# A change to a kernel

A Trainium2 kernel in raw Bass. Each change is traced through the code before it is run; then its result is given, and at the end why.

## The inputs

From the reference program:

~~~python
kernel_name = 'mk_macaron_d1_jaxref_r4_be4fd2'
~~~

The reference program's inputs, by name, type and shape:

~~~text
L0_attn_x: float32 [2, 4096, 256]
L0_attn_Wq: float32 [256, 256]
L0_attn_Wk: float32 [256, 256]
L0_attn_Wv: float32 [256, 256]
L0_attn_Wb: float32 [256, 4]
L0_attn_conv_q_w: float32 [256, 1, 4]
L0_attn_conv_k_w: float32 [256, 1, 4]
L0_attn_conv_v_w: float32 [256, 1, 4]
L0_attn_rms_w: float32 [64]
L0_attn_Wo: float32 [256, 256]
L0_ffn_gate_w: float32 [256, 8]
L0_ffn_w1: float32 [8, 256, 128]
L0_ffn_w2: float32 [8, 128, 256]
L0_ffn_w3: float32 [8, 256, 128]
~~~

## The kernel

This version passes the check below. Parts that the changes do not touch are left out, as marked.

~~~python
from contextlib import ExitStack
import concourse.bass as bass
from concourse import mybir
ACT = mybir.ActivationFunctionType
ALU = mybir.AluOpType
AX = mybir.AxisListType
F32 = mybir.dt.float32
F32R = mybir.dt.float32r
F16 = mybir.dt.float16
I32 = mybir.dt.int32
B, L, D = 2, 4096, 256
EPS = 1e-5
ROW = 264
NSB = 8
NHB = 2 * NSB
GROUPS = [[[0], [1], [2, 3], [4, 5], [6, 7]],
          [[0, 1], [2, 3], [4, 5], [6], [7]]]
NTM, TM = 16, 39
COST = {
    "z": 0.165, "ab": 0.107, "y": 0.43, "htr": 0.107, "gpm": 0.18, "kqs": 0.32, "tr": 0.1, "sm": 0.11, "pt": 0.07, "otr": 0.16,
    "vtr": 0.165, "wo": 0.58, "tok": 0.055, "lgm": 0.055, "rk": 0.05, "am": 0.035, "m21": 0.055, "ktr": 0.11, "prepp": 0.2,
    "nb": 0.07, "ab2": 0.16, "act": 0.52, "bt": 0.16, "gd": 0.16, "hi": 0.31, "hth": 0.26, "kt": 0.26, "mb": 0.16, "mba": 0.26, "o2": 0.52,
    "oev": 0.48, "oth": 0.48, "prepa": 0.78, "sa": 0.25, "sl": 0.2, "sqs": 0.52, "ssa": 0.26, "t0": 0.57, "yc": 0.48, "xna": 0.49,
    "cv": 0.66, "h": 0.26, "htl": 0.33, "lan": 0.3, "lge": 0.16, "ln": 0.25, "lo": 0.33, "mbv": 0.33, "ms": 0.34, "on": 0.6, "otl": 0.6,
    "pm": 0.33, "prep": 0.4, "r": 0.17, "r2": 0.33, "res": 0.66, "scal": 0.09, "ssv": 0.33, "sv": 0.26, "vt": 0.6,
    "halo": 0.2, "kap": 2.9, "lanz": 0.9, "lop": 0.62, "mbd": 0.7, "rs": 0.96, "rso": 1.6, "zero": 0.3, "const": 0.2,
}
class Sem:
    def __init__(self, handle, name):
        self.handle, self.name, self.count, self.owner, self.times = handle, name, 0, None, {0: 0.0}
    def now(self):
        return (self, self.count)
class Queue:
    moving = 0.0
    def __init__(self, name, cost, late):
        self.late = late
        self.name, self.cost, self.ops, self.reached, self.clock = name, cost, [], {}, 0.0
    def wait(self, *tokens):
        for sem, val in tokens:
            self.clock = max(self.clock, sem.times[val])
            if self.reached.get(sem, 0) < val:
                self.reached[sem] = val
                self.ops.append((None, sem, val))
    def op(self, fn, sem, cost=None, inc=1):
        if inc == 1:
            assert sem.owner in (None, self.name)
            sem.owner = self.name
        self.clock += COST.get(sem.name, self.cost) if cost is None else cost
        sem.count += inc
        sem.times[sem.count] = self.clock + self.late
        self.ops.append((fn, sem, inc))
        return (sem, sem.count)
    def dma(self, fn, sem, hold=0.73, cost=None, lead=0.65, tail=0.95):
        tok = self.op(fn, sem, cost, 16)
        Queue.moving = max(Queue.moving, self.clock + lead) + hold
        sem.times[sem.count] = Queue.moving + tail
        return tok
    def turn(self, fn, sem, hold, cost):
        return self.dma(fn, sem, hold, cost, 0.15)
    def run(self, eng):
        for fn, sem, val in self.ops:
            if fn is None:
                eng.wait_ge(sem.handle, val)
            else:
                ins = fn(eng)
                if sem is not None:
                    ins.then_inc(sem.handle, val)
class Banks:
    def __init__(self):
        self.free, self.kept = [], {}
    def give(self, bank, *read):
        for key, (b, tokens) in self.kept.items():
            if b is bank:
                tokens[key] = read
                del self.kept[key]
                return
        self.free.append((bank, read))
    def keep(self, bank, key, tokens):
        for i, (b, read) in enumerate(self.free):
            if b is bank:
                del self.free[i]
                tokens[key] = read
                return
        self.kept[key] = (bank, tokens)
class Work:
    def __init__(self, tokens, banks):
        self.tokens, self.banks, self.live = tokens, banks, []
    def go(self, strand, slack=0.0):
        self.live.append([strand, slack, next(strand)])
    def found(self, deps):
# ... lines 91 to 105 left out
    def run(self):
        while self.live:
# ... lines 108 to 120 left out
            if best is None:
                raise RuntimeError(f"no step can go on: {[(s[0].__name__, [d for d in s[2][1] if d and isinstance(d[0], str) and d not in self.tokens]) for s in self.live]}")
            _, s, toks = best
            eng = s[2][0]
            eng.wait(*toks)
            try:
                s[2] = s[0].send(self.banks.free.pop(0)[0] if len(s[2]) > 2 else None)
            except StopIteration:
                self.live.remove(s)
class Region:
    def __init__(self, tensor, size):
        self.t, self.size, self.off = tensor, size, 0
    def take(self, shape, dt=F32):
        n = 1
        for s in shape[1:]:
            n *= s
        words = (n * (2 if dt == F16 else 4) + 3) // 4
        words = (words + 7) // 8 * 8
        a = self.t[:, self.off:self.off + words]
        self.off += words
        assert self.off <= self.size, (self.off, self.size)
        if dt != F32:
            a = a.bitcast(dt)
        a = a[:, 0:n]
        if len(shape) > 2:
            names = " ".join(f"a{i}" for i in range(len(shape) - 1))
            a = a.rearrange(f"p ({names}) -> p {names}", **{f"a{i}": s for i, s in enumerate(shape[1:])})
        return a
def halves(group):
    return [h for s in group for h in (2 * s, 2 * s + 1)]
def group_of(ph, h):
    for g, grp in enumerate(GROUPS[ph]):
        if h // 2 in grp:
            return g, halves(grp).index(h)
def macaron(nc, x, Wq, Wk, Wv, Wb, cqw, ckw, cvw, rms_w, Wo, gate_w, w1, w2, w3, out):
    ctx = ExitStack()
    sems = {}
    def S(name):
        if name not in sems:
            sems[name] = Sem(ctx.enter_context(nc.semaphore(name)), name)
        return sems[name]
    dram = lambda name, shape, dt=F32: nc.dram_tensor(name, shape, dt, kind="Internal").ap()
    PE, AC, VE, PO, SP = (
        Queue(n, c, late) for n, c, late in (("pe", 0.1, 0.2), ("act", 0.3, 0.15), ("dve", 0.3, 0.13), ("pool", 1.04, 0.15), ("sp", 0.48, 0)))
    flat2 = lambda a: a.rearrange("p a b -> p (a b)")
    flat3 = lambda a: a.rearrange("p a b c -> p (a b c)")
    x1d, x2d = dram("x1d", [B, L, D]), dram("x2d", [B, L, D])
    XS = [dram(f"xs{i}", [TM * 128, ROW]) for i in range(4)]
    YD = [dram(f"yd{i}", [TM * 128, D]) for i in range(5)]
    w13d = [dram(f"w13d{i}", [128, 4096], F16) for i in range(2)]
    def region(name, words):
        return Region(ctx.enter_context(nc.sbuf_tensor(name, [128, words], F32)), words)
    ZC, ZR, ZX, ZY = region("zc", 6288), region("zr", 7480), region("zx", 23840), region("zy", 15520)
    bank_t = [ctx.enter_context(nc.psum_tensor(f"bk{i}", [128, 512], F32)) for i in range(4)]
    ZB = ctx.enter_context(nc.psum_tensor("zb", [128, 2, 512], F32))
    KQB = ctx.enter_context(nc.psum_tensor("kqb", [128, 512], F32))
    SBK = ctx.enter_context(nc.psum_tensor("sbk", [128, 512], F32))
    banks = Banks()
    kqb_b, sbk_b, zb_b = KQB[:, :], SBK[:, :], [ZB[:, b, :] for b in range(2)]
    for b in [t[:, :] for t in bank_t] + [kqb_b, sbk_b] + zb_b:
        banks.give(b)
    T = {}
    work = Work(T, banks)
    go = work.go
    BANK = True
    ident = ZC.take([128, 128])
    tri16 = ZC.take([128, 128], F16)
    ones16 = ZC.take([128, 128], F16)
    trilp = ZC.take([128, 64])
    bmask = ZC.take([128, 2, 32])
    hsel = ZC.take([128, 2])
    half = ZC.take([128, 2])
    iT = ZC.take([128, 40])
    rev8 = ZC.take([128, 8])
    tri9 = ZC.take([128, 9, 8])
    WA = [ZC.take([128, 2, 3, 256], F16) for _ in range(2)]
    WO = ZC.take([128, 2, 256])
    BW = [ZC.take([128, 2, 4], F16) for _ in range(2)]
    GW = [ZC.take([128, 2, 8], F16) for _ in range(2)]
    cw = ZC.take([128, 3, 2, 4])
    amax, scl, usc = (ZC.take([128, 8]) for _ in range(3))
    am8, ubh = (ZC.take([128, 1]) for _ in range(2))
    amd = ZC.take([128, 8])
    slot = [ZC.take([128, 2, NTM], I32) for _ in range(10)]
    tab = [ZC.take([128, 40], I32) for _ in range(10)]
    ett = [ZC.take([128, 40]) for _ in range(10)]
    xg = [ZC.take([128, 4, 256]) for _ in range(2)]
    zrow = ZC.take([128, ROW])
    rows = ZR.take([128, NTM, ROW])
    rows16 = rows.bitcast(F16)
    xT = [ZR.take([128, 4, 128], F16) for _ in range(4)]
    lg = [ZR.take([128, NTM, 8]) for _ in range(2)]
    RT = {n: ZR.take([128, NTM, 8]) for n in ("d", "oh1", "oh2", "x", "sl", "w")}
    RM = {n: ZR.take([128, NTM]) for n in ("m1", "r", "m2", "sum", "rc")}
    slotf = ZR.take([128, 2, NTM])
    mask = ZR.take([128, NTM + 1, 8], F16)
    cnt_i = ZR.take([128, 8], I32)
    tl8 = ZR.take([128, 8])
    ts9 = ZR.take([128, 9])
    ts9p = ZR.take([128, 9, 8])
    cmp7 = ZR.take([128, TM, 7])
    def norm_buffers(Z):
        return {"st": [Z.take([128, 6]) for _ in range(4)], "mv": [Z.take([128, 4, 2]) for _ in range(2)],
                "ve": [Z.take([128, 4]) for _ in range(2)], "rs": [Z.take([128, 4]) for _ in range(2)],
                "nb": [Z.take([128, 4]) for _ in range(2)], "xn": [Z.take([128, 256]) for _ in range(2)]}
    NB = {"r": norm_buffers(ZR)}
    def expert_buffers(Z):
        eb = {}
        eb["W13"] = [Z.take([128, 2, 8, 256], F16) for _ in range(2)]
        eb["W2"] = Z.take([128, 8, 256])
        eb["xe"] = [Z.take([128, 4, 256], F16) for _ in range(4)]
        eb["sr"] = [Z.take([128, TM, 8]) for _ in range(2)]
        eb["oneh"] = Z.take([128, TM, 8])
# ... lines 234 to 237 left out
        eb["ys"] = [Z.take([128, 4, 256]) for _ in range(2)]
        return eb
    EB = [expert_buffers(ZY)]
    ZY.off = 0
    EB.append(expert_buffers(ZX))
    zx_experts = ZX.off
    ZX.off = 0
    wst = ZX.take([128, 2, 8, 256])
    ast = ZX.take([128, 2, 4, 256])
    gst = ZX.take([128, 2, 8])
    bst = ZX.take([128, 2, 4])
    cwr = ZX.take([128, 3, 2, 4])
    rmc = ZX.take([128, 1])
    iota_i = ZX.take([128, 128], I32)
    iota_f = ZX.take([128, 128])
    onesrow = ZX.take([128, 128])
    ZX.off = 0
    KQ, Vt, PM, epr = ([None] * 4 for _ in range(4))
    def half_block(Z, i):
        KQ[i] = Z.take([128, 2, 2, 4, 2, 64])
        Vt[i] = Z.take([128, 2, 2, 256])
        PM[i] = Z.take([128, 4, 4, 64])
        epr[i] = Z.take([128, 4, 4])
    for i in (0, 1):
        half_block(ZX, i)
    NB["a"] = norm_buffers(ZX)
    xrow = [ZX.take([128, 512], F16) for _ in range(4)]
    xnT = [ZX.take([128, 4, 2, 272], F16) for _ in range(2)]
    tz = [ZX.take([128, 2, 256]) for _ in range(2)]
    sq = [ZX.take([128, 2, 256]) for _ in range(3)]
    Vc = [ZX.take([128, 2, 256]) for _ in range(2)]
    bet, kap, gam = (ZX.take([128, 4, 4]) for _ in range(3))
    ssk = ZX.take([128, 4, 4])
    gp = ZX.take([128, 8, 2, 2])
    gl = ZX.take([128, 32])
    Gd = ZX.take([128, 32, 32])
    Ll = ZX.take([128, 32, 32])
    Ml = ZX.take([128, 32, 32])
    tl = ZX.take([128, 256])
    assert ZX.off >= zx_experts
    Go = [ZX.take([128, 8, 4, 32]) for _ in range(2)]
    off = ZX.off
    Mx = ZX.take([128, 32, 32])
    MT = ZX.take([128, 32, 32])
    AB = ZX.take([128, 4, 32])
    MB = [ZX.take([128, 4, 64]) for _ in range(2)]
    xq = [ZX.t[:, off + 1024 * i:off + 1024 * i + 1024].rearrange("p (n d) -> p n d", n=4) for i in range(2)]
    for i in (2, 3):
        half_block(ZY, i)
    SS = ZY.take([128, 4, 128])
    Rb = [ZY.take([128, 4, 64]) for _ in range(2)]
    mB = ZY.take([128, 4, 128])
    KT = [ZY.take([128, 4, 64]) for _ in range(2)]
    Ot = [ZY.take([128, 2, 256]) for _ in range(2)]
    o2 = ZY.take([128, 2, 256])
    ms = ZY.take([128, 8])
    mse, rso = ([ZY.take([128, 8]) for _ in range(2)] for _ in range(2))
    oT = [ZY.take([128, 4, 128]) for _ in range(2)]
    xres = [ZY.take([128, 2, 256]) for _ in range(4)]
    def const(fn):
        PO.wait(S("const").now())
        return PO.op(fn, S("const"))
    const(lambda e: e.memset(zrow, 0.0))
    T["zrow",] = const(lambda e: e.memset(half[:, 1:2], -0.5))
    const(lambda e: e.memset(half[:, 0:1], 0.5))
    const(lambda e: e.iota(iota_i, [[1, 128]], base=0, channel_multiplier=-1))
    const(lambda e: e.tensor_copy(iota_f, iota_i))
    const(lambda e: e.tensor_scalar(ident, iota_f, 0.0, None, op0=ALU.is_equal))
    T["ident",] = const(lambda e: e.memset(onesrow, 1.0))
    def constants():
        yield PO, [("ident",)]
        const(lambda e: e.tensor_scalar(tri16, iota_f, 0.0, None, op0=ALU.is_gt))
        const(lambda e: e.memset(ones16, 1.0))
        for q in range(2):
            const(lambda e, q=q: e.tensor_scalar(
                trilp[64 * q:64 * q + 64, :], iota_f[64 * q:64 * q + 64, 64 * q:64 * q + 64], 0.0, None, op0=ALU.is_ge))
        const(lambda e: e.iota(iota_i[:, 0:40], [[1, 40]], base=0, channel_multiplier=0))
        const(lambda e: e.tensor_copy(iT, iota_i[:, 0:40]))
        t = const(lambda e: e.tensor_scalar(rev8, iT[:, 0:8], -1.0, 8.0, op0=ALU.mult, op1=ALU.add))
        VE.wait(t)
        T["tri9",] = VE.op(lambda e: e.tensor_tensor(
# ... lines 319 to 323 left out
        for q in range(2):
            T["const",] = const(lambda e, q=q: e.memset(hsel[64 * q:64 * q + 64, q:q + 1], 1.0))
        PO.wait(T["const",])
    def table():
        yield AC, [("zrow",)]
        T["table",] = AC.op(lambda e: e.activation(ubh, half[:, 1:2], ACT.Silu), S("table"))
    def loads():
# ... lines 331 to 353 left out
        for i in (2, 3):
            yield SP, [("o", 8 * i)]
            yield from zero_rows(i, 0, 39)
    def zero_rows(i, t0, t1):
        yield SP, [("zrow",)]
        T["zero", i, t0] = SP.dma(lambda e: e.dma_start(
            XS[i].rearrange("(t p) c -> p t c", p=128)[:, t0:t1, :], zrow.unsqueeze(1).to_broadcast([128, t1 - t0, ROW])), S(f"zero{i}{t0}"), 0.37 * (t1 - t0))
    def vprep(fn, *w):
        VE.wait(S("prep").now(), *w)
        return VE.op(fn, S("prep"))
    def aprep(fn, *w):
        AC.wait(*w)
        return AC.op(fn, S("prepa"))
    def scales(c0, c1):
        n = c1 - c0
        bk = yield PE, [S("prep").now(), ("ident",)], BANK
# ... lines 370 to 382 left out
        vprep(lambda e: e.tensor_scalar(ui, ai, float(10 << 23), None, op0=ALU.subtract))
    def split16(hi, lo, src, col, *w):
        yield AC, [S("prep").now(), *w]
        th = aprep(lambda e: e.activation(hi, src, ACT.Copy, scale=scl[:, col:col + 1]))
        yield VE, [th]
        T["split", col] = vprep(lambda e: e.scalar_tensor_tensor(lo, src, scl[:, col:col + 1], hi, op0=ALU.mult, op1=ALU.subtract))
# ... lines 389 to 401 left out
        for kk in range(2):
# ... lines 403 to 422 left out
    def save():
        eb = EB[0]
        yield SP, [("w13", 0), ("y", 40)]
        for i in range(2):
            T["wsave",] = SP.dma(lambda e, i=i: e.dma_start(w13d[i], flat3(eb["W13"][i])), S("wsave"), 2.9)
    NORM = {"r0": (VE, AC, VE), "r1": (AC, AC, PO), "a": (AC, AC, PO)}
    def norm(tag, n, src, toks, finish):
        nb = NB[tag]
        mv, ve, rs = (nb[k][n % 2] for k in ("mv", "ve", "rs"))
        yield VE, list(toks) + ([T["agg", tag]] if ("agg", tag) in T else [])
        for li in range(4):
            t = VE.op(lambda e, li=li: e.bn_stats(nb["st"][li], src[li]), S("ln"), 0.33)
        yield VE, [t] + ([("nf", tag, n - 2)] if n > 1 else [])
        for li in range(4):
            t = T["agg", tag] = VE.op(lambda e, li=li: e.bn_aggr(mv[:, li, :], nb["st"][li]), S("ln"), 0.1)
        yield VE, [t]
        t = VE.op(lambda e: e.tensor_scalar(ve, mv[:, :, 1], EPS, None, op0=ALU.add), S("ln"), 0.07)
        yield PO, [t, ("zrow",)]
        T["rs", tag, n] = PO.op(lambda e: e.tensor_tensor(rs, ve, half[:, 1:2].to_broadcast([128, 4]), op=ALU.pow), S("rs"))
        yield VE, [("rs", tag, n)]
        T["nb", tag, n] = VE.op(lambda e: e.scalar_tensor_tensor(nb["nb"][n % 2], mv[:, :, 0], -1.0, rs, op0=ALU.mult, op1=ALU.mult), S("nb"))
        for li in range(4):
            go(finish(li))
    def norm_rows(tag, n, li, src, hi, lo, free):
        nb = NB[tag]
        mv, rs = (nb[k][n % 2] for k in ("mv", "rs"))
        i = 4 * n + li
        xn = nb["xn"][i % 2]
        by_x, by_hi, by_lo = NORM[tag if tag == "a" else f"r{n // NHB}"]
        yield by_x, [("rs", tag, n), ("nb", tag, n)] + ([("row", tag, i - 2)] if i > 1 else [])
        if by_x is VE:
            tn = VE.op(lambda e: e.tensor_scalar(xn, src, mv[:, li, 0:1], rs[:, li:li + 1], op0=ALU.subtract, op1=ALU.mult), S("ln"), 0.32)
        else:
            tn = AC.op(lambda e: e.activation(xn, src, ACT.Identity, scale=rs[:, li:li + 1], bias=nb["nb"][n % 2][:, li:li + 1]), S("xna"))
        T.setdefault(("nf_", tag, n), []).append(tn)
        if len(T["nf_", tag, n]) == 4:
            T["nf", tag, n] = tuple(T["nf_", tag, n])
        yield by_hi, [tn] + free
        if by_hi is AC:
            th = AC.op(lambda e: e.activation(hi, xn, ACT.Copy), S("hi"))
        else:
            th = VE.op(lambda e: e.tensor_copy(hi, xn), S("hiv"), 0.2)
        yield by_lo, [th, tn] + free
        if by_lo is VE:
            to = VE.op(lambda e: e.tensor_tensor(lo, xn, hi, op=ALU.subtract), S("lo"))
        else:
            to = PO.op(lambda e: e.tensor_tensor(lo, xn, hi, op=ALU.subtract), S("lop"))
        T["row", tag, i] = (th, to)
    def xq_loads():
        for h in range(NHB):
            yield SP, [("nf", "r", h - 2)] if h > 1 else []
            for b in range(2):
                T["xq", h] = SP.dma(lambda e, h=h, b=b: e.dma_start(
                    xq[h % 2][:, b::2, :], x[b, 256 * h:256 * h + 256, :].rearrange("(j p) d -> p j d", p=128)), S(f"xq{h % 2}"))
    def route_front(ph, h, src, toks):
        n = NHB * ph + h
        g, q = group_of(ph, h)
        gn = 5 * ph + g
        def finish(li):
            i = 4 * (n % 4) + li
            z = (4 * n + li) % 4
            yield from norm_rows("r", n, li, src[li], rows16[:, i, 0:256], rows16[:, i, 256:512], [("scat", n - 4)] if n > 3 else [])
            yield SP, list(T["row", "r", 4 * n + li]) + ([("xT", n - 1)] if n else [])
            T["xTl", n, li] = SP.turn(lambda e: e.dma_start_transpose(xT[z], rows16[:, i, 0:512]), S(f"xT{z}"), 0.45, 1.18)
        yield from norm("r", n, src, toks, finish)
        go(route_logits(n, g, q, gn))
    def route_logits(n, g, q, gn):
        bk = yield PE, [("gate",)] + [("xTl", n, li) for li in range(4)], BANK
        for li in range(4):
            for j, (a, w) in enumerate(((0, 0), (2, 0), (0, 1))):
                for kk in range(2):
                    t = PE.op(lambda e, a=a, w=w, kk=kk, li=li, j=j: e.matmul(
                        bk[:, 8 * li:8 * li + 8], xT[li][:, a + kk, :], GW[w][:, kk, :],
                        start=(j == 0 and kk == 0), stop=(j == 2 and kk == 1)), S("lgm"))
        T["xT", n] = t
        yield VE, [t] + ([("lgf", gn - 2)] if gn > 1 else [])
        T["lg", n] = VE.op(lambda e: e.tensor_scalar(flat2(lg[gn % 2][:, 4 * q:4 * q + 4, :]), bk[:, 0:32], usc[:, 0:1], None, op0=ALU.mult), S("lge"))
        banks.give(bk, T["lg", n])
    def route_fronts():
        for h in range(NHB):
            yield from route_front(0, h, [xq[h % 2][:, li, :] for li in range(4)], [("xq", h)])
        for h in range(NHB):
            yield from route_front(1, h, [xres[(2 * h + li // 2) % 4][:, li % 2, :] for li in range(4)], [("x2", 2 * h), ("x2", 2 * h + 1)])
    def route_tops():
        for ph in range(2):
            for g, grp in enumerate(GROUPS[ph]):
                hs = halves(grp)
                nt = 4 * len(hs)
                n0 = NHB * ph + hs[0]
                r0 = 4 * (n0 % 4)
                NS = 2 * nt + 7
                gi = 5 * ph + g
                yield from route_top(ph, g, gi, nt, n0, r0, NS)
    def route_top(ph, g, gi, nt, n0, r0, NS):
        LG = lg[gi % 2][:, 0:nt, :]
        R = {k: a[:, 0:nt, :] for k, a in RT.items()}
        M = {k: a[:, 0:nt] for k, a in RM.items()}
# ... lines 520 to 528 left out
        tx = v(lambda e: e.tensor_scalar(R["x"], R["x"], 1.0, None, op0=ALU.subtract))
        def silu():
            yield AC, [tx]
            T["sl", gi] = AC.op(lambda e: e.activation(R["sl"], R["x"], ACT.Silu), S("sl"))
# ... lines 533 to 556 left out
        bk = yield PE, [t, ("const",)], BANK
# ... lines 558 to 606 left out
    def scatters():
        for ph in range(2):
            for g, grp in enumerate(GROUPS[ph]):
                gi = 5 * ph + g
                hs = halves(grp)
                NS = 8 * len(hs) + 7
# ... lines 613 to 630 left out
    for ph in range(2):
        for g, grp in enumerate(GROUPS[ph]):
            NS = 16 * len(grp) + 7
# ... lines 634 to 674 left out
    def expert_up(ph):
        eb = EB[ph]
        r0, ld = 8, 0
        for u, (p_, g, t, n, NS) in enumerate(pairs):
# ... lines 679 to 684 left out
                def ld(e, t=t, r0=r0, gi=gi, NS=NS):
                    if not regs:
                        regs.extend(e.alloc_register(f"expert{j}") for j in range(16))
                    m = min(8, NS - t)
                    return e.load(regs[r0:r0 + m], tab[gi][0:1, t:t + m])
# ... lines 690 to 692 left out
            for m in range(n):
                for j, (a, w) in enumerate(((0, 0), (2, 0), (0, 1))):
                    for kk in range(2):
                        def mm(e, m=m, j=j, a=a, w=w, kk=kk, u=u, bk=bk, r=r0 + t % 8 + m):
                            if j == 0 and kk == 0:
                                vals[u][m] = e.snap(regs[r], min_val=0, max_val=7 * 256)
                            wv = eb["W13"][w][:, kk, :, :].rearrange("p e h -> p (e h)")[:, bass.ds(vals[u][m], 256)]
                            return e.matmul(bk[:, 256 * m:256 * m + 256], eb["xe"][u % 4][:, a + kk, 128 * m:128 * m + 128], wv,
                                            start=(j == 0 and kk == 0), stop=(j == 2 and kk == 1))
# ... lines 702 to 705 left out
        _, g, t, n, NS = pairs[u]
# ... lines 707 to 719 left out
    def expert_turn(ph):
        eb = EB[ph]
        for u, (p_, g, t, n, NS) in enumerate(pairs):
            if p_ != ph:
                continue
            bk = yield PE, [("h", u), ("ident",)] + ([("y", u - 2)] if u > 1 else []), BANK
            for m in range(n):
                tt = PE.op(lambda e, m=m, u=u, bk=bk: e.transpose(bk[:, 128 * m:128 * m + 128], eb["hh"][u % 2][:, m, :], ident), S("htr"))
            T["tr", u] = tt
            go(expert_parts(ph, u, n, bk, tt))
    def expert_parts(ph, u, n, bk, tt):
        hT = flat2(EB[ph]["hT"][u % 2])[:, 0:128 * n]
        yield AC, [tt] + ([("y", u - 2)] if u > 1 else [])
        T["hT", u] = AC.op(lambda e: e.activation(hT, bk[:, 0:128 * n], ACT.Copy), S("hth"))
        banks.give(bk, T["hT", u])
# ... lines 735 to 741 left out
                def mm(e, m=m, u=u, bk=bk):
                    wv = eb["W2"].rearrange("p e h -> p (e h)")[:, bass.ds(vals[u][m], 256)]
                    return e.matmul(bk[:, 256 * m:256 * m + 256], eb["hT"][u % 2][:, m, :], wv, start=True, stop=True)
# ... lines 745 to 747 left out
    def expert_out(ph, u, bk, ty):
        _, g, t, n, NS = pairs[u]
# ... lines 750 to 752 left out
        yield AC, [ty] + ([("ysf", k - 2)] if k > 1 else [])
        ty = AC.op(lambda e: e.activation(flat2(ys)[:, 256 * m0:256 * (m0 + n)], bk[:, 0:256 * n], ACT.Copy, scale=0.5), S("yc"))
        banks.give(bk, ty)
        if m0 + n == 4 or t + n == NS:
            t0 = t - m0
            yield SP, [ty] + ([("g", 0, h) for h in halves(GROUPS[0][g])] if ph else [])
            T["ysf", k] = SP.dma(lambda e: e.dma_start(
                YD[g][128 * t0:128 * (t + n), :].rearrange("(n q) d -> q n d", q=128), ys[:, 0:m0 + n, :]), S(f"ys{k % 2}"), 1.46)
            if t + n == NS:
                T["yd", ph, g] = (T["ysf", k], T["ysf", k - 1])
                if u == half_pairs - 1:
                    T["zy",] = tuple(S(n).now() for n in ("ab", "sa", "h", "htr", "hth", "y", "yc", "sv")) + T["yd", ph, g] + (T["wsave",],)
    def gathers(ph, source, sink):
        for h in range(NHB):
            n = NHB * ph + h
            k = n % 2
            g, q = group_of(ph, h)
# ... lines 770 to 772 left out
            if n > 1:
                free = [("xgs", n - 2)] + ([("nf", "a", n - 2)] if n - 2 < NHB else [])
            yield SP, free + ([("x2s", 2 * h), ("x2s", 2 * h + 1)] if ph else [("yd", ph, g)])
            for b in range(2):
# ... lines 777 to 779 left out
            for c in range(2):
                for li in range(4):
                    yield PO, [tx, ("slot", ph, g), ("yd", ph, g), t.get(li)]
                    t[li] = PO.dma(lambda e, li=li, c=c, k=k, gi=gi, q=q, yd=yd: e.indirect_dma_start(
                        xg[k][:, li, :], None, yd, bass.IndirectOffsetOnAxis(ap=slot[gi][:, c, 4 * q + li:4 * q + li + 1], axis=0),
                        compute_op=ALU.add), S(f"g{c}{k}{li}"), 0.37)
                    if c:
                        T["gt", n, li] = t[li]
            T["g", ph, h] = tuple(t.values())
            go(gather_store(n, k, h, sink, tuple(t.values())))
    def gather_store(n, k, h, sink, toks):
        yield SP, toks
        for b in range(2):
            t = SP.dma(lambda e, b=b: e.dma_start(
                sink[b, 256 * h:256 * h + 256, :].rearrange("(j p) d -> p j d", p=128), xg[k][:, b::2, :]), S(f"xs{k}"))
        T["xgs", n] = t
    def slot_free(h):
        return [("zy",)] if h in (2, 3) else []
    def attention_start():
        yield PO, [("wa",), ("const",)]
        T["zx",] = T["wa",]
        for p in range(2):
            T["xnT0",] = PO.op(lambda e, p=p: e.memset(xnT[p][:, :, :, 0:16], 0.0), S("zero"))
        for i, b in enumerate(zb_b):
            banks.keep(b, ("zb", i), T)
    def norms():
        for h in range(NHB):
            p = h % 2
            order = [(b, j) for b in range(2) for j in range(2)]
            def finish(i, h=h, p=p):
                b, j = order[i]
                yield from norm_rows("a", h, i, src[i], xrow[i][:, 0:256], xrow[i][:, 256:512], [("xnTl", h - 1, i)] if h else [])
                yield SP, (list(T["row", "a", 4 * h + i]) + ([("proj", h - 2)] if h > 1 else [])
                           + [("halo", h - 1) if h else ("xnT0",)])
                T["xnTl", h, i] = SP.turn(lambda e: e.dma_start_transpose(
                    xnT[p][:, :, b, 16 + 128 * j:144 + 128 * j], xrow[i]), S(f"xnT{4 * p + i}"), 0.45, 1.18)
            src = [xg[p][:, 2 * j + b, :] for b, j in order]
            yield from norm("a", h, src, [("gt", h, 2 * j + b) for b, j in order] + ([("zx",)] if h == 0 else []), finish)
            if h:
                yield PO, [("xnTl", h - 1, i) for i in range(4)] + ([("proj", h - 2)] if h > 1 else []) + [("xnT0",)]
                T["halo", h] = PO.op(lambda e, p=p: e.tensor_copy(xnT[p][:, :, :, 13:16], xnT[1 - p][:, :, :, 269:272]), S("halo"))
            else:
                T["halo", h] = T["xnT0",]
    def projections():
        n = 0
        for h in range(NHB):
            p = h % 2
            for w, hp in ((0, 0), (0, 1), (1, 0), (1, 1), (2, 0), (2, 1)):
                yield PE, ([("xnTl", h, i) for i in range(4)] + [("halo", h), ("wa",), ("zb", 0), ("zb", 1)]
                           + ([("cv", n - 1)] if n else []))
                for b in range(2):
                    for j, (a, ww) in enumerate(((0, 0), (2, 0), (0, 1))):
                        for kk in range(2):
                            t = PE.op(lambda e, b=b, j=j, a=a, ww=ww, kk=kk, w=w, hp=hp, p=p: e.matmul(
                                ZB[:, b, 0:259], WA[ww][:, kk, w, 128 * hp:128 * hp + 128], xnT[p][:, a + kk, b, 13:272],
                                start=(j == 0 and kk == 0), stop=(j == 2 and kk == 1)), S("z"))
                go(convolve(h, w, hp, n, t))
                n += 1
            go(squares(h, t))
            T["projz", h] = t
    def convolve(h, w, hp, n, t):
        s4 = h % 4
        tb = tz[n % 2]
        yield AC, [t, ("wa",)] + ([("silu", n - 2)] if n > 1 else [("zx",)])
        t = AC.op(lambda e: e.activation(tb, ZB[:, :, 0:256], ACT.Copy, scale=cw[:, w, hp, 0:1]), S("t0"))
        for q in range(1, 4):
            yield VE, [t]
            t = VE.op(lambda e, q=q: e.scalar_tensor_tensor(tb, ZB[:, :, q:q + 256], cw[:, w, hp, q:q + 1], tb, op0=ALU.mult, op1=ALU.add), S("cv"))
        T["cv", n] = t
        if w < 2:
            dst = KQ[s4][:, hp, :, :, w, :]
            i = (2 * w + hp) % 3
            yield AC, [t] + ([("chunk", 4 * (h - 4) + 3)] if h > 3 else slot_free(h))
            t = T["silu", n] = T["kq", h, w, hp] = AC.op(lambda e: e.activation(dst, tb.rearrange("p b (c s) -> p b c s", c=4), ACT.Silu), S("act"))
            before = (h - 1, 2 * w + hp + 3) if 2 * w + hp < 2 and h else (h, 2 * w + hp - 3)
            before = {0: ("ssq", h - 1, 1), 1: ("ssq", h - 1, 0), 2: ("ssq", h - 1, 1), 3: ("ssq", h, 0)}[2 * w + hp]
            yield AC, [t] + ([before] if before[1] >= 0 else [])
            T["sq", h, w, hp] = AC.op(lambda e: e.activation(sq[i].rearrange("p b (c s) -> p b c s", c=4), dst, ACT.Square), S("sqs"))
        else:
            yield AC, [t] + ([("vtr", h - 1)] if h else [])
            T["silu", n] = T["vc", h, hp] = AC.op(lambda e: e.activation(Vc[hp], tb, ACT.Silu), S("act"))
    def squares(h, tz_):
        p, s4 = h % 2, h % 4
        def sums(w, bk):
            for i in range(4):
                b, j = divmod(i, 2)
                for hp in range(2):
                    t = PE.op(lambda e, i=i, b=b, j=j, hp=hp: e.matmul(
                        bk[:, 4 * i + 2 * hp:4 * i + 2 * hp + 2], sq[(2 * w + hp) % 3][:, b, 128 * j:128 * j + 128], hsel, start=True, stop=True), S("tok"))
            return t
        v = lambda fn: VE.op(fn, S("scal"))
        bk = yield PE, [("sq", h, 0, 0), ("sq", h, 0, 1), ("const",)], BANK
        t = T["ssq", h, 0] = sums(0, bk)
        yield VE, [t] + ([("kap", h - 1), ("gam", h - 1)] if h else [])
        t = T["ssk", h] = v(lambda e: e.tensor_copy(ssk, bk[:, 0:16].rearrange("p (i c) -> p i c", c=4)))
        banks.give(bk, t)
        def kappa():
            yield PO, [t] + ([("vt", h - 1)] if h else [])
            T["kap", h] = PO.op(lambda e: e.tensor_tensor(kap, ssk, half[:, 0:1].unsqueeze(1).to_broadcast([128, 4, 4]), op=ALU.pow), S("kap"))
        go(kappa())
        bk2 = yield PE, [("sq", h, 1, 0), ("sq", h, 1, 1)], BANK
        sums(1, bk2)
        for i in range(4):
            b, j = divmod(i, 2)
            for n, (a, ww) in enumerate(((0, 0), (2, 0), (0, 1))):
                for kk in range(2):
                    t2 = PE.op(lambda e, i=i, b=b, j=j, n=n, a=a, ww=ww, kk=kk: e.matmul(
                        bk2[:, 32 + 4 * i:36 + 4 * i], xnT[p][:, a + kk, b, 16 + 128 * j:144 + 128 * j], BW[ww][:, kk, :],
                        start=(n == 0 and kk == 0), stop=(n == 2 and kk == 1)), S("tok"))
        T["ssq", h, 1] = t2
        T["proj", h] = (t2, tz_)
        yield AC, [t2] + ([("gam", h - 1)] if h else [])
        tb = AC.op(lambda e: e.activation(bet, bk2[:, 32:48].rearrange("p (i h) -> p i h", h=4), ACT.Tanh, scale=ubh[:, 0:1]), S("bt"))
        yield VE, [tb] + ([("epf", h - 4)] if h > 3 else slot_free(h))
        T["ep", h] = v(lambda e: e.tensor_scalar(epr[s4], bk2[:, 0:16].rearrange("p (i c) -> p i c", c=4), 64.0 * EPS, None, op0=ALU.mult))
        banks.give(bk2, T["ep", h])
        yield VE, [t] + ([("gam", h - 1)] if h else [])
        t3 = v(lambda e: e.reciprocal(gam, ssk))
        t4 = v(lambda e: e.tensor_scalar(bet, bet, 0.5, 0.5, op0=ALU.mult, op1=ALU.add))
        yield VE, [t3, t4]
        t5 = v(lambda e: e.tensor_tensor(gam, gam, bet, op=ALU.mult))
        yield VE, [t5] + ([("gl", h // 2 - 1)] if h > 1 else [])
        for pp in range(2):
            for q in range(2):
                c0 = 4 * (h % 2) + pp
                t6 = v(lambda e, pp=pp, q=q, c0=c0: e.tensor_copy(
                    gp[64 * q:64 * q + 64, c0:c0 + 3:2, :, :].rearrange("p j b x -> p b j x"),
                    gam[64 * pp:64 * pp + 64, :, q::2].rearrange("p (b j) x -> p b j x", b=2)))
        T["gpk", h] = T["gam", h] = t6
    def products():
        for h in range(NHB):
            s4 = h % 4
            for cc in range(4):
                bk = yield PE, [("kq", h, w, hp) for w in range(2) for hp in range(2)] + products_free(h), BANK
                for u in range(4):
                    b, hp = divmod(u, 2)
                    for q in range(2):
                        r = slice(64 * q, 64 * q + 64)
                        t = PE.op(lambda e, b=b, hp=hp, u=u, r=r, cc=cc, bk=bk, s4=s4: e.matmul(
                            bk[r, 128 * u:128 * u + 128], KQ[s4][r, hp, b, cc, 0, :], flat2(KQ[s4][r, hp, b, cc, :, :]),
                            start=True, stop=True), S("gpm"))
                go(products_out(h, cc, bk, t))
            for b in range(2):
                bk = yield PE, [("vc", h, 0), ("vc", h, 1), ("ident",), ("kap", h)] + ([("r", 4 * (h - 4) + 3)] if h > 3 else slot_free(h)), BANK
                for j in range(2):
                    for hp in range(2):
                        t = PE.op(lambda e, b=b, j=j, hp=hp, bk=bk: e.transpose(
                            bk[:, 256 * j + 128 * hp:256 * j + 128 * hp + 128], Vc[hp][:, b, 128 * j:128 * j + 128], ident), S("vtr"))
                if b:
                    T["vtr", h] = t
                go(values(h, b, bk, t))
    def products_free(h):
        k = h // 2
        return (([("chunk", 4 * (h - 4) + 3)] if h > 3 else slot_free(h)) + ([("gdf", k - 1)] if k else []) + ([("gof", k - 2)] if k > 1 else []))
    def products_out(h, cc, bk, t):
        s4 = h % 4
# ... lines 936 to 950 left out
    def values(h, b, bk, t):
        s4 = h % 4
        yield VE, [t, ("kap", h)] + ([("r", 4 * (h - 4) + 3)] if h > 3 else slot_free(h))
        t = VE.op(lambda e: e.tensor_tensor(
            Vt[s4][:, b, :, :].rearrange("p j (h i) -> p (j h) i", i=64), bk.rearrange("p (x i) -> p x i", i=64),
            kap[:, 2 * b:2 * b + 2, :].rearrange("p j h -> p (j h)").unsqueeze(2).to_broadcast([128, 8, 64]), op=ALU.mult), S("vt"))
        banks.give(bk, t)
        T["vtb", h, b] = t
        if ("vtb", h, 1 - b) in T:
            T["vt", h] = (t, T["vtb", h, 1 - b])
# ... lines 961 to 992 left out
            tmd = T["mbd", G] = PO.op(lambda e, mb=mb, c=c: e.tensor_tensor(
                mb.rearrange("p u (x i) -> p u x i", x=2), MT[:, 4 * c:4 * c + 4, :].unsqueeze(2).to_broadcast([128, 4, 2, 32]),
                bmask.unsqueeze(1).to_broadcast([128, 4, 2, 32]), op=ALU.mult), S("mbd"))
# ... lines 996 to 1032 left out
    def state_start():
        yield PO, [("zy",)]
        PO.op(lambda e: e.memset(SS, 0.0), S("zero"))
        T["ss",] = PO.op(lambda e: e.memset(mB, 0.0), S("zero"))
        banks.keep(kqb_b, ("kqb",), T)
        banks.keep(sbk_b, ("sbk",), T)
# ... lines 1039 to 1087 left out
    def state_copy(G, ts, tq):
        yield AC, [ts, tq]
        for q in range(2):
            r = slice(64 * q, 64 * q + 64)
            T["ssa", G] = AC.op(lambda e, r=r: e.activation(SS[r, :, r], sv_[r], ACT.Copy), S("ssa"))
    def residuals():
        for t in range(4 * NSB):
            z = t % 4
            yield SP, [("xgs", t // 2)] + ([("x2s", t - 4), ("nf", "r", NHB + t // 2 - 2)] if t > 3 else [("zy",)])
            T["xres", t] = SP.dma(lambda e, z=z, t=t: e.dma_start(xres[z], x1d[:, 128 * t:128 * t + 128, :].rearrange("b p d -> p b d")), S(f"xres{z}"))
    def outputs():
        for t in range(4 * NSB):
# ... lines 1100 to 1105 left out
            yield VE, [tt] + ([T["mse", t - 1]] if t else [])
            tm = T["ms", t] = VE.op(lambda e: e.tensor_reduce(ms, o2.rearrange("p b (h i) -> p (b h) i", i=64), AX.X, ALU.add), S("ms"), 0.6)
            yield VE, [tm, ("ep", h)] + ([T["rso", t - 2]] if t > 1 else [])
            tm = T["mse", t] = VE.op(lambda e, oi=oi, s4=s4, j=j: e.scalar_tensor_tensor(
                mse[oi].rearrange("p (b h) -> p b h", b=2), ms.rearrange("p (b h) -> p b h", b=2), 1.0 / 64,
                epr[s4][:, j::2, :], op0=ALU.mult, op1=ALU.add), S("ms"), 0.1)
            if j:
                T["epf", h] = tm
            yield PO, [tm] + ([T["on", t - 2]] if t > 1 else [])
            tr = T["rso", t] = PO.op(lambda e, oi=oi: e.tensor_tensor(rso[oi], mse[oi], half[:, 1:2].to_broadcast([128, 8]), op=ALU.pow), S("rso"))
            yield VE, [tr, tt]
            to = T["on", t] = VE.op(lambda e, ov=ov, oi=oi: e.tensor_tensor(ov, ov, rso[oi].unsqueeze(2).to_broadcast([128, 8, 64]), op=ALU.mult), S("on"))
            bk = yield PE, [to], BANK
            for u in range(4):
                b, hp = divmod(u, 2)
                tt = PE.op(lambda e, u=u, b=b, hp=hp, bk=bk, oi=oi: e.transpose(bk[:, 128 * u:128 * u + 128], Ot[oi][:, b, 128 * hp:128 * hp + 128], ident), S("otr"))
            T["otf", t] = tt
            bv = bk.rearrange("p (u x) -> p u x", u=4)
            yield AC, [tt] + ([T["wo", t - 2]] if t > 1 else [])
            th = AC.op(lambda e, bv=bv, oi=oi: e.activation(oT[oi], bv, ACT.Copy), S("oth"))
            banks.give(bk, th)
            bk = yield PE, [th], BANK
            for b in range(2):
                for hp in range(2):
                    tw = PE.op(lambda e, b=b, hp=hp, bk=bk, oi=oi: e.matmul(
                        bk[:, 256 * b:256 * b + 256], oT[oi][:, 2 * b + hp, :], WO[:, hp, :], start=(hp == 0), stop=(hp == 1)), S("wo"))
            T["wo", t] = tw
            go(add_residual(t, z, bk, tw))
    def add_residual(t, z, bk, tw):
        xv = flat2(xres[z])
        yield VE, [tw, ("xres", t)]
        T["x2", t] = VE.op(lambda e: e.tensor_tensor(xv, bk, xv, op=ALU.add), S("res"))
        banks.give(bk, T["x2", t])
        yield SP, [T["x2", t]]
        T["x2s", t] = SP.dma(lambda e: e.dma_start(x2d[:, 128 * t:128 * t + 128, :].rearrange("b p d -> p b d"), xres[z]), S(f"xst{z}"))
    def attention_end():
        last = 6 * NHB - 1
        yield SP, [("cv", last), ("vt", NHB - 1), ("mt", NSB - 1), ("chunk", 4 * (NHB - 2) - 1), ("r", 4 * (NHB - 2) - 1), ("epf", NHB - 3),
                   ("proj", NHB - 1), ("kap", NHB - 1), ("silu", last), ("wsave",), ("ep", NHB - 1), ("gam", NHB - 1), ("zy",)]
        eb = EB[1]
        for i in range(2):
            SP.dma(lambda e, i=i: e.dma_start(flat3(eb["W13"][i]), w13d[i]), S("wload"), 2.9)
        t = SP.dma(lambda e: e.dma_start(eb["W2"], w2.rearrange("e p d -> p e d")), S("wload"), 2.9)
        T["wload",] = T["w13", 1] = T["w2", 1] = t
        for b in zb_b:
            banks.give(b, T["cv", last])
        G = 8 * NSB - 1
        yield PE, [("o", G), ("ssa", G)]
        banks.give(kqb_b, T["o", G])
        banks.give(sbk_b, T["ssa", G])
    for strand, slack in (
            (table(), 0), (loads(), 0), (xq_loads(), 0), (weights(), 0), (constants(), 0),
            (route_fronts(), 0), (route_tops(), 0), (scatters(), 0),
            (expert_loads(0), 0), (expert_up(0), 0), (expert_turn(0), 0), (expert_down(0), 0),
            (gathers(0, x, x1d), 0), (attention_start(), 0), (norms(), 0), (projections(), 0), (products(), 0), (lanes(), 0),
            (state_start(), 0), (merges(), 0), (keys(), 0), (states(), 0), (residuals(), 0), (outputs(), 0), (attention_end(), 0),
            (expert_loads(1), 0), (expert_up(1), 0), (expert_turn(1), 0), (expert_down(1), 0), (gathers(1, x2d, out), 0)):
        go(strand, slack)
    work.run()
    SP.wait(*[S(f"xst{i}").now() for i in range(4)], *[S(f"xs{i}").now() for i in range(2)])
    with nc.Block() as block:
        @block.sync
        def _(e):
            SP.run(e)
        @block.gpsimd
        def _(e):
            PO.run(e)
        @block.scalar
        def _(e):
            AC.run(e)
        @block.vector
        def _(e):
            VE.run(e)
        @block.tensor
        def _(e):
            PE.run(e)
    ctx.close()
_INS = ['L0_attn_x', 'L0_attn_Wq', 'L0_attn_Wk', 'L0_attn_Wv', 'L0_attn_Wb', 'L0_attn_conv_q_w', 'L0_attn_conv_k_w', 'L0_attn_conv_v_w', 'L0_attn_rms_w', 'L0_attn_Wo', 'L0_ffn_gate_w', 'L0_ffn_w1', 'L0_ffn_w2', 'L0_ffn_w3']
_OUTS = [((2, 4096, 256), 'float32')]
def kernel(**inputs):
    import numpy as _np
    import concourse.bacc as _bacc
    from concourse import mybir as _mybir
    from concourse.bass_utils import run_bass_kernel_spmd as _run
    nc = _bacc.Bacc("TRN2", target_bir_lowering=False, num_devices=1)
    arrays, args = {}, []
    for name in _INS:
# ... lines 1193 to 1196 left out
        args.append(nc.dram_tensor(f"in_{name}_dram", a.shape, _mybir.dt.from_np(a.dtype), kind="ExternalInput").ap())
    for i, (shape, dtype) in enumerate(_OUTS):
        dt = _mybir.dt.from_np(_np.dtype(dtype))
        args.append(nc.dram_tensor(f"out_{i}_dram", shape, dt, kind="ExternalOutput").ap())
    macaron(nc, *args)
    r = _run(nc, [arrays], core_ids=[0])
    got = tuple(r.results[0][f"out_{i}_dram"] for i in range(len(_OUTS)))
    return got[0]
~~~

## The check

Each version is built for the chip and then run in the instruction-level simulator with its race detector on. The run must end, and the outputs must be finite and agree with the reference within bounds. A version can fail by a data race, a semaphore race, a deadlock, NaN or inf, wrong values, a read of memory that it has not written, or a refusal by the build. The simulator fills memory that was never written with NaN and refuses most reads of bytes that still belong to an earlier tile. The race detector takes semaphore waits and drains, with what follows from them, as order. Queue order serves between TensorE's matmuls and transposes, except in the row-tile case below; on another engine it does not order a compute instruction's write after an earlier compute instruction's read, whatever the distance. It also counts as data races, when nothing orders them, two engines on one PSUM bank and 32-partition quadrant, reads included; two matmuls from different row tiles of one tiling mode into one bank and quadrant; and two Pool instructions in which different Q7 cores both read or both write the same 16 partitions, the cores being counted from each operand's start partition. A wait on an engine's compute instruction covers its earlier compute instructions. Most reads of SBUF or PSUM bytes last written under another tensor's name are refused, padding included.

## Change 1, to the kernel above

~~~diff
--- before.py
+++ after.py
@@ -17,13 +17,13 @@
           [[0, 1], [2, 3], [4, 5], [6], [7]]]
 NTM, TM = 16, 39
 COST = {
-    "z": 0.165, "ab": 0.107, "y": 0.43, "htr": 0.107, "gpm": 0.18, "kqs": 0.32, "tr": 0.1, "sm": 0.11, "pt": 0.07, "otr": 0.16,
+    "z": 0.28, "ab": 0.107, "y": 0.43, "htr": 0.107, "gpm": 0.18, "kqs": 0.32, "tr": 0.1, "sm": 0.11, "pt": 0.07, "otr": 0.16,
     "vtr": 0.165, "wo": 0.58, "tok": 0.055, "lgm": 0.055, "rk": 0.05, "am": 0.035, "m21": 0.055, "ktr": 0.11, "prepp": 0.2,
     "nb": 0.07, "ab2": 0.16, "act": 0.52, "bt": 0.16, "gd": 0.16, "hi": 0.31, "hth": 0.26, "kt": 0.26, "mb": 0.16, "mba": 0.26, "o2": 0.52,
     "oev": 0.48, "oth": 0.48, "prepa": 0.78, "sa": 0.25, "sl": 0.2, "sqs": 0.52, "ssa": 0.26, "t0": 0.57, "yc": 0.48, "xna": 0.49,
     "cv": 0.66, "h": 0.26, "htl": 0.33, "lan": 0.3, "lge": 0.16, "ln": 0.25, "lo": 0.33, "mbv": 0.33, "ms": 0.34, "on": 0.6, "otl": 0.6,
     "pm": 0.33, "prep": 0.4, "r": 0.17, "r2": 0.33, "res": 0.66, "scal": 0.09, "ssv": 0.33, "sv": 0.26, "vt": 0.6,
-    "halo": 0.2, "kap": 2.9, "lanz": 0.9, "lop": 0.62, "mbd": 0.7, "rs": 0.96, "rso": 1.6, "zero": 0.3, "const": 0.2,
+    "hal": 0.2, "zh": 0.11, "kap": 2.9, "lanz": 0.9, "lop": 0.62, "mbd": 0.7, "rs": 0.96, "rso": 1.6, "zero": 0.3, "const": 0.2,
 }
 class Sem:
     def __init__(self, handle, name):
@@ -170,14 +170,13 @@
     w13d = [dram(f"w13d{i}", [128, 4096], F16) for i in range(2)]
     def region(name, words):
         return Region(ctx.enter_context(nc.sbuf_tensor(name, [128, words], F32)), words)
-    ZC, ZR, ZX, ZY = region("zc", 6288), region("zr", 7480), region("zx", 23840), region("zy", 15520)
-    bank_t = [ctx.enter_context(nc.psum_tensor(f"bk{i}", [128, 512], F32)) for i in range(4)]
-    ZB = ctx.enter_context(nc.psum_tensor("zb", [128, 2, 512], F32))
+    ZC, ZR, ZX, ZY = region("zc", 6288), region("zr", 7480), region("zx", 23920), region("zy", 15520)
+    bank_t = [ctx.enter_context(nc.psum_tensor(f"bk{i}", [128, 512], F32)) for i in range(6)]
     KQB = ctx.enter_context(nc.psum_tensor("kqb", [128, 512], F32))
     SBK = ctx.enter_context(nc.psum_tensor("sbk", [128, 512], F32))
     banks = Banks()
-    kqb_b, sbk_b, zb_b = KQB[:, :], SBK[:, :], [ZB[:, b, :] for b in range(2)]
-    for b in [t[:, :] for t in bank_t] + [kqb_b, sbk_b] + zb_b:
+    kqb_b, sbk_b = KQB[:, :], SBK[:, :]
+    for b in [t[:, :] for t in bank_t] + [kqb_b, sbk_b]:
         banks.give(b)
     T = {}
     work = Work(T, banks)
@@ -261,8 +260,9 @@
     for i in (0, 1):
         half_block(ZX, i)
     NB["a"] = norm_buffers(ZX)
-    xrow = [ZX.take([128, 512], F16) for _ in range(4)]
-    xnT = [ZX.take([128, 4, 2, 272], F16) for _ in range(2)]
+    xrow = [ZX.take([128, 4, 2, 128], F16) for _ in range(2)]
+    xnT = [ZX.take([128, 2, 4, 256], F16) for _ in range(2)]
+    zh, zt, hb = ([ZX.take([128, 6, 2, 3]) for _ in range(2)] for _ in range(3))
     tz = [ZX.take([128, 2, 256]) for _ in range(2)]
     sq = [ZX.take([128, 2, 256]) for _ in range(3)]
     Vc = [ZX.take([128, 2, 256]) for _ in range(2)]
@@ -798,54 +798,66 @@
     def attention_start():
         yield PO, [("wa",), ("const",)]
         T["zx",] = T["wa",]
-        for p in range(2):
-            T["xnT0",] = PO.op(lambda e, p=p: e.memset(xnT[p][:, :, :, 0:16], 0.0), S("zero"))
-        for i, b in enumerate(zb_b):
-            banks.keep(b, ("zb", i), T)
+        T["hb", 0] = PO.op(lambda e: e.memset(hb[0], 0.0), S("zero"))
     def norms():
         for h in range(NHB):
             p = h % 2
             order = [(b, j) for b in range(2) for j in range(2)]
             def finish(i, h=h, p=p):
                 b, j = order[i]
-                yield from norm_rows("a", h, i, src[i], xrow[i][:, 0:256], xrow[i][:, 256:512], [("xnTl", h - 1, i)] if h else [])
-                yield SP, (list(T["row", "a", 4 * h + i]) + ([("proj", h - 2)] if h > 1 else [])
-                           + [("halo", h - 1) if h else ("xnT0",)])
-                T["xnTl", h, i] = SP.turn(lambda e: e.dma_start_transpose(
-                    xnT[p][:, :, b, 16 + 128 * j:144 + 128 * j], xrow[i]), S(f"xnT{4 * p + i}"), 0.45, 1.18)
+                yield from norm_rows("a", h, i, src[i], xrow[b][:, 0:2, j, :], xrow[b][:, 2:4, j, :], [("xnTl", h - 1, b)] if h else [])
+                if ("row", "a", 4 * h + (i ^ 1)) not in T:
+                    return
+                yield SP, list(T["row", "a", 4 * h + i] + T["row", "a", 4 * h + (i ^ 1)]) + ([("proj", h - 2)] if h > 1 else [("zx",)])
+                T["xnTl", h, b] = SP.turn(lambda e: e.dma_start_transpose(
+                    xnT[p][:, b, :, :].rearrange("p a (j s) -> p (a j) s", j=2), flat3(xrow[b])), S(f"xnT{2 * p + b}"), 0.9, 1.25)
             src = [xg[p][:, 2 * j + b, :] for b, j in order]
             yield from norm("a", h, src, [("gt", h, 2 * j + b) for b, j in order] + ([("zx",)] if h == 0 else []), finish)
-            if h:
-                yield PO, [("xnTl", h - 1, i) for i in range(4)] + ([("proj", h - 2)] if h > 1 else []) + [("xnT0",)]
-                T["halo", h] = PO.op(lambda e, p=p: e.tensor_copy(xnT[p][:, :, :, 13:16], xnT[1 - p][:, :, :, 269:272]), S("halo"))
-            else:
-                T["halo", h] = T["xnT0",]
     def projections():
-        n = 0
         for h in range(NHB):
             p = h % 2
             for w, hp in ((0, 0), (0, 1), (1, 0), (1, 1), (2, 0), (2, 1)):
-                yield PE, ([("xnTl", h, i) for i in range(4)] + [("halo", h), ("wa",), ("zb", 0), ("zb", 1)]
-                           + ([("cv", n - 1)] if n else []))
-                for b in range(2):
-                    for j, (a, ww) in enumerate(((0, 0), (2, 0), (0, 1))):
-                        for kk in range(2):
-                            t = PE.op(lambda e, b=b, j=j, a=a, ww=ww, kk=kk, w=w, hp=hp, p=p: e.matmul(
-                                ZB[:, b, 0:259], WA[ww][:, kk, w, 128 * hp:128 * hp + 128], xnT[p][:, a + kk, b, 13:272],
-                                start=(j == 0 and kk == 0), stop=(j == 2 and kk == 1)), S("z"))
-                go(convolve(h, w, hp, n, t))
-                n += 1
+                n = 6 * h + 2 * w + hp
+                bk = yield PE, [("xnTl", h, b) for b in range(2)] + [("hb", h), ("wa",)] + ([("silu", n - 2)] if n > 1 else [("zx",)]), BANK
+                for j, (a, ww) in enumerate(((0, 0), (2, 0), (0, 1))):
+                    for kk in range(2):
+                        t = PE.op(lambda e, j=j, a=a, ww=ww, kk=kk, w=w, hp=hp, p=p, bk=bk: e.matmul(
+                            bk, WA[ww][:, kk, w, 128 * hp:128 * hp + 128], xnT[p][:, :, a + kk, :],
+                            start=(j == 0 and kk == 0), stop=(j == 2 and kk == 1)), S("z"))
+                go(convolve(h, w, hp, n, bk, t))
             go(squares(h, t))
-            T["projz", h] = t
-    def convolve(h, w, hp, n, t):
+            if h + 1 < NHB:
+                go(halo(h))
+    def halo(h):
+        z, zt_, o = zh[h % 2], zt[h % 2], hb[(h + 1) % 2]
+        cq = lambda q, m: cw[:, :, :, q].rearrange("p w k -> p (w k)").unsqueeze(2).unsqueeze(3).to_broadcast([128, 6, 2, m])
+        m = lambda fn: PO.op(fn, S("hal"))
+        yield PO, [("zh", h, i) for i in range(6)] + ([("hbf", h - 1, i) for i in range(6)] if h else [])
+        t = m(lambda e: e.tensor_tensor(o, z, cq(0, 3), op=ALU.mult))
+        for q in (1, 2):
+            yield PO, [t]
+            t = m(lambda e, q=q: e.tensor_tensor(zt_[:, :, :, 0:3 - q], z[:, :, :, q:3], cq(q, 3 - q), op=ALU.mult))
+            yield PO, [t]
+            t = m(lambda e, q=q: e.tensor_tensor(o[:, :, :, 0:3 - q], o[:, :, :, 0:3 - q], zt_[:, :, :, 0:3 - q], op=ALU.add))
+        T["hb", h + 1] = t
+    def convolve(h, w, hp, n, bk, t):
         s4 = h % 4
+        n6 = 2 * w + hp
         tb = tz[n % 2]
-        yield AC, [t, ("wa",)] + ([("silu", n - 2)] if n > 1 else [("zx",)])
-        t = AC.op(lambda e: e.activation(tb, ZB[:, :, 0:256], ACT.Copy, scale=cw[:, w, hp, 0:1]), S("t0"))
+        z = bk.rearrange("p (b s) -> p b s", b=2)
+        yield AC, [t, ("wa",), ("hb", h)] + ([("silu", n - 2)] if n > 1 else [("zx",)]) + ([("hb", h - 1)] if h > 1 else [])
+        if h + 1 < NHB:
+            T["zh", h, n6] = AC.op(lambda e: e.activation(zh[h % 2][:, n6, :, :], z[:, :, 253:256], ACT.Copy), S("zh"))
+        th = AC.op(lambda e: e.activation(tb[:, :, 0:3], hb[h % 2][:, n6, :, :], ACT.Copy), S("t0"), 0.11)
+        T["hbf", h, n6] = th
+        th = AC.op(lambda e: e.activation(tb[:, :, 3:256], z[:, :, 0:253], ACT.Copy, scale=cw[:, w, hp, 0:1]), S("t0"))
+        t = th
         for q in range(1, 4):
             yield VE, [t]
-            t = VE.op(lambda e, q=q: e.scalar_tensor_tensor(tb, ZB[:, :, q:q + 256], cw[:, w, hp, q:q + 1], tb, op0=ALU.mult, op1=ALU.add), S("cv"))
+            t = VE.op(lambda e, q=q: e.scalar_tensor_tensor(
+                tb[:, :, 3 - q:256], z[:, :, 0:253 + q], cw[:, w, hp, q:q + 1], tb[:, :, 3 - q:256], op0=ALU.mult, op1=ALU.add), S("cv"))
         T["cv", n] = t
+        banks.give(bk, t)
         if w < 2:
             dst = KQ[s4][:, hp, :, :, w, :]
             i = (2 * w + hp) % 3
@@ -884,7 +896,7 @@
             for n, (a, ww) in enumerate(((0, 0), (2, 0), (0, 1))):
                 for kk in range(2):
                     t2 = PE.op(lambda e, i=i, b=b, j=j, n=n, a=a, ww=ww, kk=kk: e.matmul(
-                        bk2[:, 32 + 4 * i:36 + 4 * i], xnT[p][:, a + kk, b, 16 + 128 * j:144 + 128 * j], BW[ww][:, kk, :],
+                        bk2[:, 32 + 4 * i:36 + 4 * i], xnT[p][:, b, a + kk, 128 * j:128 * j + 128], BW[ww][:, kk, :],
                         start=(n == 0 and kk == 0), stop=(n == 2 and kk == 1)), S("tok"))
         T["ssq", h, 1] = t2
         T["proj", h] = (t2, tz_)
@@ -1147,8 +1159,6 @@
             SP.dma(lambda e, i=i: e.dma_start(flat3(eb["W13"][i]), w13d[i]), S("wload"), 2.9)
         t = SP.dma(lambda e: e.dma_start(eb["W2"], w2.rearrange("e p d -> p e d")), S("wload"), 2.9)
         T["wload",] = T["w13", 1] = T["w2", 1] = t
-        for b in zb_b:
-            banks.give(b, T["cv", last])
         G = 8 * NSB - 1
         yield PE, [("o", G), ("ssa", G)]
         banks.give(kqb_b, T["o", G])
~~~

### Trace

1. The hunks, in order:
   - COST: "z" changes, "halo" becomes "hal", and "zh" is added.
   - Memory: ZX grows from 23840 to 23920 words. PSUM becomes six `bk` banks plus KQB and SBK, and ZB goes.
   - Buffers: `xrow` becomes 2 x [128,4,2,128] and `xnT` becomes 2 x [128,2,4,256]. `zh`, `zt` and `hb` are new, two of each at [128,6,2,3].
   - `attention_start`: the xnT memsets and `banks.keep` go; a memset of `hb[0]` comes in.
   - `norms`: one transpose per batch b, and no halo copy.
   - `projections`: a pool bank for each (w,hp), with N=512.
   - `halo`: a new Pool strand.
   - `convolve`: reads `bk`, takes its first three columns from `hb`, and releases the bank.
   - `squares`: reindexes xnT.
   - `attention_end`: no longer returns the ZB banks.

2. COST feeds only `sem.times`, that is, the scheduler's estimates. Semaphore ownership is asserted: "zh" and "t0" are only on AC and "hal" only on PO, so `assert sem.owner in (None, self.name)` holds.

3. Does ZX fit? In words:
   - Two half blocks of 2048+1024+1024+16 give 8224.
   - Norm buffers of 608 give 8832, xrow 1024 gives 9856, xnT 2048 gives 11904.
   - Six small buffers at 40 give 12144.
   - tz 1024, sq 1536 and Vc 1024 give 15728.
   - bet/kap/gam 48, ssk 16, gp 32 and gl 32 give 15856.
   - Gd/Ll/Ml 3072 and tl 256 give 19184.
   - Go 2048 gives 21232; Mx and MT give 23280; AB 128 and MB 512 give 23920.

   That is exactly the region. The old layout reached 23808 of 23840.

4. SBUF total: 6288+7480+23920+15520 = 53208 words, or 212832 bytes per partition. The Trainium skill's SBUF page gives 224 KiB less 16 KiB of DMA scratch, about 208 KiB; next to nothing remains. Small constants of the builder itself are not visible. PSUM holds 6+1+1 = 8 banks, all of it.

5. Aliases in ZX. The staging tensors (wst, ast and the small ones) end near word 6600, below `hb` at about 12000, so the memset of `hb[0]` hits none. `xq` moves with Mx, to words 21232 to 23280, above the experts, since `assert ZX.off >= zx_experts` held at 19072 and now stands at 19184.

6. Transpose layout. `flat3(xrow[b])` orders the columns as (a, j, 128), eight blocks. The destination `"p a (j s) -> p (a j) s"` has eight blocks in the same order, stride 128. The hi halves sit in a=0,1 and lo in a=2,3, so `xnT[p][:, :, a + kk, :]` and beta's `[:, b, a + kk, 128 * j:...]` select the right features.

7. Is a transpose issued once, with both rows in? `order` puts i=0,1 in b=0 and i=2,3 in b=1, so `i ^ 1` is the partner. The first finisher returns; the second sees both "row" keys and waits for all four tokens. Rewriting `xrow[b]` at h waits ("xnTl", h-1, b) in both the hi and lo steps. Rewriting `xnT[p]` waits ("proj", h-2), whose `(t2, tz_)` covers the last matmuls of each kind. For h<2 it waits ("zx",). Semaphore `xnT{2p+b}` is reused at h+2 only after PE waited for its count. All transposes are on SP, one stream, so the corruption that the DMA page warns of does not arise.

8. Shapes. `hi` is now [128,2,128] while `xn` is [128,256], in `activation(hi, xn, ...)` and the Pool subtract; `bk` [128,512] faces a [128,2,256] moving operand. Would the builder want equal shapes? Element counts agree, 256 and 512, and each order is row-major, so the instructions are well formed for the hardware. The printed code usually matches shapes by hand, and the Trainium skill does not say whether a rank difference is refused. This stays a residual risk.

9. Halo arithmetic. Columns s=0..2 need the sum over q with s+q<3 of cw[q]·z[253+s+q]. `o = z * cq(0,3)` gives q=0; q=1 adds z[1:3] into o[0:2]; q=2 adds z[2:3] into o[0:1]. In the block, `tb[3:256]` takes z[0:253], then `tb[3-q:256]` adds z[0:253+q]; both have 253+q columns. All tb columns are written before VE reads them, since its wait on the second t0 covers the first. `n6` matches `"p w k -> p (w k)"` at stride 4.

10. Halo order. Trip h=0: AC reads hb[0], memset and awaited through ("hb",0); halo(0) waits for six zh tokens and writes hb[1]. Trip h=1: halo(1) overwrites hb[0] after the six ("hbf",0,i). Trip h=2: AC overwrites zh[0] after ("hb",1), halo(0)'s last step; zt[0] is rewritten after a wait on halo(2)'s own first Pool op, which covers older Pool ones. Each later Pool step waits for t. Last: halo(14) writes hb[1] for h=15, and no zh is written at h=15. The Pool operands have three free dims, as `mbd` already uses on Pool.

11. Could the PSUM bank race? AC reads bk for zh and t0, VE waits for t0, and each cv waits for its predecessor. `banks.give(bk, t)` carries the last cv, so PE's next use follows every reader. The six matmuls use start only on the first, covering the whole bank with one accumulation group.

12. Could bank taking deadlock? PE takes a bank only after ("hb", h) and ("silu", n-2) exist; `convolve` then needs nothing further to reach cv and `give`. At most a few projection banks are out, and the holder never needs a second. Part of `Work.run` is left out.

13. tb reuse: AC waits ("silu", n-2) before writing tz[n%2], and VE's earlier writes precede that silu. For n<2, ("zx",) stands in.

14. `attention_end` overwrites ZX from SP. It waits for ("silu", last), an AC op later than all zh and hb accesses; AC had waited for ("hb",15), which covers Pool's zt and hb work. ("proj",15) covers xnT, and thereby xrow's transposes. ("cv", last) still exists, with n=95. Removing the ZB release matches the removed keep.

15. Weighing. No race, unwritten read or arithmetic slip was found. What remains is a possible build refusal over operand ranks (step 8) or the thin margin (step 4); unseen uses of removed names in left-out lines cannot be judged. The riskiest new access is Pool's overwrite of `hb` while AC may still read it, closed by `("hbf", h - 1, i) for i in range(6)`. The forecast is that the version passes.

Verdict before the run: it passes the check (chance of passing: 79 in 100).

### Result

The version passed the check.

## Why change 1 passed

A near version failed with a data race:

~~~text
PsumBankConflict: PSUM bank conflict (core 0): DVE READ(bk0) and the earlier Activation READ(bk0) both use PSUM bank 0, partitions 0-31, and nothing orders them: the earlier instruction is Activation instruction #208 and engine DVE is only synchronized with Activation instructions through #207.
Prior Instruction I-5167 : ACT Activation out=[dt.float32@zx_set+11904:[[23920, 128], [1, 6]]] in=[dt.float32@bk0_set+253:[[512, 128], [256, 2], [1, 3]], 0, 1, 0] func=ActivationFunctionType.Copy  update:S[zh]++1
[cut]
~~~

From that version to this one:

~~~diff
--- before.py
+++ after.py
@@ -833,5 +833,5 @@
         cq = lambda q, m: cw[:, :, :, q].rearrange("p w k -> p (w k)").unsqueeze(2).unsqueeze(3).to_broadcast([128, 6, 2, m])
         m = lambda fn: PO.op(fn, S("hal"))
-        yield PO, [("zh", h)] + ([("hbf", h - 1)] if h else [])
+        yield PO, [("zh", h, i) for i in range(6)] + ([("hbf", h - 1, i) for i in range(6)] if h else [])
         t = m(lambda e: e.tensor_tensor(o, z, cq(0, 3), op=ALU.mult))
         for q in (1, 2):
@@ -839,5 +839,6 @@
             t = m(lambda e, q=q: e.tensor_tensor(zt_[:, :, :, 0:3 - q], z[:, :, :, q:3], cq(q, 3 - q), op=ALU.mult))
             yield PO, [t]
-            t = T["hb", h + 1] = m(lambda e, q=q: e.tensor_tensor(o[:, :, :, 0:3 - q], o[:, :, :, 0:3 - q], zt_[:, :, :, 0:3 - q], op=ALU.add))
+            t = m(lambda e, q=q: e.tensor_tensor(o[:, :, :, 0:3 - q], o[:, :, :, 0:3 - q], zt_[:, :, :, 0:3 - q], op=ALU.add))
+        T["hb", h + 1] = t
     def convolve(h, w, hp, n, bk, t):
         s4 = h % 4
@@ -846,10 +847,9 @@
         z = bk.rearrange("p (b s) -> p b s", b=2)
         yield AC, [t, ("wa",), ("hb", h)] + ([("silu", n - 2)] if n > 1 else [("zx",)]) + ([("hb", h - 1)] if h > 1 else [])
+        if h + 1 < NHB:
+            T["zh", h, n6] = AC.op(lambda e: e.activation(zh[h % 2][:, n6, :, :], z[:, :, 253:256], ACT.Copy), S("zh"))
         th = AC.op(lambda e: e.activation(tb[:, :, 0:3], hb[h % 2][:, n6, :, :], ACT.Copy), S("t0"), 0.11)
-        if n6 == 5:
-            T["hbf", h] = th
+        T["hbf", h, n6] = th
         th = AC.op(lambda e: e.activation(tb[:, :, 3:256], z[:, :, 0:253], ACT.Copy, scale=cw[:, w, hp, 0:1]), S("t0"))
-        if h + 1 < NHB:
-            tz_ = T["zh", h] = AC.op(lambda e: e.activation(zh[h % 2][:, n6, :, :], z[:, :, 253:256], ACT.Copy), S("zh"))
         t = th
         for q in range(1, 4):
@@ -858,5 +858,5 @@
                 tb[:, :, 3 - q:256], z[:, :, 0:253 + q], cw[:, w, hp, q:q + 1], tb[:, :, 3 - q:256], op0=ALU.mult, op1=ALU.add), S("cv"))
         T["cv", n] = t
-        banks.give(bk, t, *([tz_] if h + 1 < NHB else []))
+        banks.give(bk, t)
         if w < 2:
             dst = KQ[s4][:, hp, :, :, w, :]
~~~

The easiest place to break is the pool bank `bk`, which two engines read. Activation reads it for `zh` and for columns 3 to 255 of `tb` (the first three come from `hb`), and Vector reads it in the three `cv` steps. PSUM reads by two engines on one bank and quadrant must be ordered; the PSUM page and the message both say so.

The line that keeps this right is the placement of `T["zh", h, n6] = AC.op(...)` before the two "t0" instructions. `t = th` names the last "t0", Vector does `yield VE, [t]`, and a wait on an engine's compute instruction covers its earlier compute instructions, so the `zh` read is covered too.

In the near version the `zh` copy came after the second "t0", while `cv` still waited only on `th`. The message shows this. The prior instruction I-5167 reads `bk0_set+253`, writes `zx_set+11904` and updates `S[zh]`; it is Activation instruction #208, and DVE is synchronized only through #207, which is likely the "t0" just before it.

The PSUM page measured ScalarE-read with VectorE-read on one bank and quadrant raising the collision, with wrong data read, so the near version's fault is a real one on trn2; on a chip it was not run.

The trace in hindsight. The forecast was right. Step 11 decided it: "AC reads bk for zh and t0, VE waits for t0". It reached the right wait but did not say that `zh` stands before "t0" in issue, which is what makes the wait cover it. Step 15 ranked the `hb` overwrite as riskiest, while the near version broke on the bank. The sums recount: ZX 23920 words, 212832 bytes, `zh[0]` at word 11904 as the message prints. The pass settles, for the build and simulator, the rank differences of step 8 and the margin of step 4. Step 12 rested in part on the left-out lines of `Work.run`.

To carry over. When a PSUM bank that two engines read gains another read, check that the instruction the other engine waits on was issued after every read of that bank, and not only after the one that feeds its data.
